# A change to a kernel

A Trainium2 kernel in Tile for eight cores. Each change is traced through the code before it is run; then its result is given, and at the end why.

## The inputs

From the reference program:

~~~python
kernel_name = 'mk_seq_postln_d1_jaxref_r8_237d5a'
~~~

The reference program's inputs, by name, type and shape, before any split over the cores:

~~~text
L0_attn_x: bfloat16 [2, 1024, 512]
L0_attn_wq: bfloat16 [512, 512]
L0_attn_wk: bfloat16 [512, 512]
L0_attn_wv: bfloat16 [512, 512]
L0_attn_wo: bfloat16 [512, 512]
L0_ffn_ln_w: bfloat16 [512]
L0_ffn_gate_w: bfloat16 [1792, 512]
L0_ffn_up_w: bfloat16 [1792, 512]
L0_ffn_down_w: bfloat16 [512, 1792]
~~~

## The kernel

This version passes the check below.

~~~python
from contextlib import ExitStack
import numpy as np
import concourse.bass as bass
from concourse import mybir
BF = mybir.dt.bfloat16
F32 = mybir.dt.float32
I32 = mybir.dt.int32
AF = mybir.ActivationFunctionType
ALU = mybir.AluOpType
AX = mybir.AxisListType
GROUPS = [list(range(8))]
PSUM = bass.MemoryType.PSUM
EPS = 1e-5
NEG = -1e30
SHIFT = 72.0
FLOOR = 74.0
BOUND = 1.05
ROUNDS = ((0, 2), (1, 3))
NW = 256 + 3 * 896
PMASK = (2, 3)
KDMA = (2, 3)
PM_ENG = {"POOL": 0.58, "DVE": 0.34}
CHUNKS = (0, 2, 1, 3)
def input_shard_spec():
    hg = ("core_a", "core_b")
    return {
        "L0_attn_wq": (hg, None),
        "L0_attn_wk": (hg, None),
        "L0_attn_wv": (hg, None),
        "L0_attn_wo": (hg, "hbm"),
        "L0_ffn_ln_w": (hg,),
        "L0_ffn_gate_w": ("hbm", hg),
        "L0_ffn_up_w": ("hbm", hg),
        "L0_ffn_down_w": (hg, "hbm"),
    }
def _tables():
    t = np.arange(1024, dtype=np.float64)
    rows = np.stack([np.cos(t), np.sin(t), -np.sin(t)])
    return np.ascontiguousarray(rows.reshape(3, 8, 128).transpose(2, 0, 1).reshape(128, 24)).astype(np.float32)
class Step:
    def __init__(self, name, eng, dur, deps, fn, acq, rel, lat):
        self.name, self.eng, self.dur, self.deps, self.fn, self.acq, self.rel, self.lat = name, eng, dur, deps, fn, acq, rel, lat
class Plan:
    SYNC = 0.16
    def __init__(self, slots):
        self.slots = dict(slots)
        self.steps = {}
        self.uses = {}
        self.soft = []
        self.bonus = {}
    def add(self, name, eng, dur, deps=(), fn=None, acq=(), rel=(), lat=0.0):
        assert name not in self.steps, name
        eng = eng if isinstance(eng, dict) else {eng: dur}
        for d in deps:
            assert d in self.steps, (name, d)
        self.steps[name] = Step(name, eng, min(eng.values()), tuple(deps), fn, tuple(acq), tuple(rel), lat)
        for k in rel:
            self.uses[k] = self.uses.get(k, 0) + 1
    def order(self):
        steps = list(self.steps.values())
        rank = {}
        users = {s.name: [] for s in steps}
        for s in steps:
            for d in s.deps:
                users[d].append(s.name)
        for a, b in self.soft:
            users[a].append(b)
        left = {s.name: len(users[s.name]) for s in steps}
        before = {s.name: list(s.deps) for s in steps}
        for a, b in self.soft:
            before[b].append(a)
        ready = [s.name for s in steps if not left[s.name]]
        topo = []
        while ready:
            n = ready.pop()
            topo.append(self.steps[n])
            for d in before[n]:
                left[d] -= 1
                if not left[d]:
                    ready.append(d)
        assert len(topo) == len(steps)
        for s in topo:
            rank[s.name] = s.dur + s.lat + self.SYNC + max([rank[u] for u in users[s.name]], default=0.0)
        for n, b in self.bonus.items():
            rank[n] += b
        free_at = {e: 0.0 for s in steps for e in s.eng}
        done, where, tag_of, out = {}, {}, {}, []
        free = dict(self.slots)
        uses = dict(self.uses)
        releases = []
        pending = sorted(steps, key=lambda s: -rank[s.name])
        now = 0.0
        while pending:
            for t, k in [r for r in releases if r[0] <= now]:
                releases.remove((t, k))
                uses[k] -= 1
                if uses[k] == 0:
                    free[tag_of[k]] += 1
            moved = False
            for s in pending:
                engs = [e for e in s.eng if free_at[e] <= now]
                if not engs or any(d not in done for d in s.deps):
                    continue
                e = min(engs, key=lambda e: s.eng[e])
                if any(done[d] + (0.0 if where[d] == e else self.SYNC) > now + 1e-9 for d in s.deps):
                    continue
                need = {}
                for tag, _ in s.acq:
                    need[tag] = need.get(tag, 0) + 1
                if any(free[t] < n for t, n in need.items()):
                    continue
                for tag, k in s.acq:
                    free[tag] -= 1
                    tag_of[k] = tag
                end = now + s.eng[e]
                free_at[e] = end
                done[s.name], where[s.name] = end + s.lat, e
                releases += [(end + self.SYNC, k) for k in s.rel]
                out.append((now, s, e))
                pending.remove(s)
                moved = True
                break
            if not moved:
                nxt = [t for t in free_at.values() if t > now] + [t for t, _ in releases if t > now]
                nxt += [t + d for t in done.values() for d in (0.0, self.SYNC) if t + d > now + 1e-9]
                assert nxt, ("stuck", [s.name for s in pending][:20])
                now = min(nxt)
        return out
def kernel(tc, ins, outs):
    nc = tc.nc
    x = ins["L0_attn_x"]
    wq, wk, wv, wo = (ins["L0_attn_w" + s] for s in "qkvo")
    lnw, gw, uw, dw = (ins["L0_ffn_" + s] for s in ("ln_w", "gate_w", "up_w", "down_w"))
    out = outs[0]
    tab_d = nc.inline_tensor(_tables(), name="rope_tab")
    with ExitStack() as st:
        cst = st.enter_context(tc.tile_pool(name="cst", bufs=1))
        wk_pool = st.enter_context(tc.tile_pool(name="work", bufs=2))
        pp = st.enter_context(tc.tile_pool(name="probs", bufs=6))
        ps_sc = st.enter_context(tc.tile_pool(name="ps_sc", bufs=2, space=PSUM))
        ps_pv = st.enter_context(tc.tile_pool(name="ps_pv", bufs=1, space=PSUM))
        ps_mm = st.enter_context(tc.tile_pool(name="ps_mm", bufs=3, space=PSUM))
        warm = cst.tile([1, 2], F32, name="warm")
        nc.vector.memset(warm[:], 0.0)
        zer = cst.tile([128, 272], BF, name="zer")
        nc.vector.memset(zer[:], 0.0)
        nc.scalar.activation(warm[:, 0:1], warm[:, 1:2], AF.Exp)
        pid = nc.sync.partition_id()
        bat = pid % 2
        xT = [cst.tile([128, 4, 256], BF, name=f"xT{c}") for c in range(4)]
        wqkv_n = cst.tile([128, 3, 512], BF, name="wqkv_n")
        for i, w in enumerate((wq, wk, wv)):
            nc.scalar.dma_start(out=wqkv_n[:, i, :], in_=w[:, :])
        tab = cst.tile([128, 3, 8], F32, name="tab")
        for c in range(4):
            nc.sync.dma_start_transpose(out=xT[c][:], in_=x[bass.ds(bat, 1), c * 256:(c + 1) * 256, :].rearrange("o t f -> (o t) f"))
            if c == 0:
                nc.scalar.dma_start(out=tab[:], in_=tab_d[:, :].rearrange("p (a b) -> p a b", a=3))
        lnw1 = cst.tile([128, 1], BF, name="lnw1")
        nc.scalar.dma_start(out=lnw1[:], in_=lnw[:].rearrange("(p o) -> p o", o=1))
        wsh = cst.tile([128, NW], BF, name="wsh")
        gu_t = cst.tile([128, 2, 896], BF, name="gu_t")
        nc.sync.dma_start_transpose(out=gu_t[:, 0], in_=gw[:, :])
        nc.sync.dma_start_transpose(out=gu_t[:, 1], in_=uw[:, :])
        nc.sync.dma_start_transpose(out=wsh[:, 0:256].rearrange("p (k n) -> p k n", k=2), in_=wo[:, :])
        nc.sync.dma_start_transpose(out=wsh[:, 2048:2944].rearrange("p (k n) -> p k n", k=7), in_=dw[:, :])
        xres = []
        for r, chs in enumerate(ROUNDS):
            n = len(chs)
            t = cst.tile([64 * n, 512], BF, name=f"xres{r}")
            for b in range(2):
                for i, c in enumerate(chs):
                    o = (b * n + i) * 32
                    nc.sync.dma_start(out=t[o:o + 32, :], in_=x[b, bass.ds(pid * 32 + c * 256, 32), :])
            xres.append(t)
        ENG = mybir.EngineType
        st.enter_context(tc.manual_schedule(engines={ENG.PE, ENG.Activation, ENG.DVE, ENG.Pool}))
        ident = cst.tile([128, 128], BF, name="ident")
        nc.gpsimd.memset(ident[:], 1.0)
        nc.gpsimd.affine_select(ident[:], ident[:], pattern=[[1, 128]], compare_op=ALU.is_equal, fill=0.0, base=0, channel_multiplier=-1)
        aug = [cst.tile([128, 2, 2, 8, 32], BF, name=f"aug{i}") for i in range(4)]
        KT = cst.tile([128, 2, 4, 1024], BF, name="KT")
        nc.vector.memset(KT[:].rearrange("p a b c -> p (a b c)"), 0.0)
        V = cst.tile([128, 8, 8, 17], BF, name="V")
        def zero_aug(i):
            nc.gpsimd.memset(aug[i][:].rearrange("p a b h d -> p (a b h d)").bitcast(F32), 0.0)
            nc.gpsimd.memset(aug[i][:, :, 1, :, 16:17], 1.0)
        zero_aug(0)
        nc.gpsimd.memset(V[:, :, :, 16:17], 1.0)
        for i in range(1, 4):
            zero_aug(i)
        mskT = cst.tile([128, 2, 128], BF, name="mskT")
        nc.gpsimd.memset(mskT[:], 0.0)
        nc.gpsimd.affine_select(mskT[:], mskT[:], pattern=[[0, 2], [1, 128]], compare_op=ALU.is_ge, fill=NEG, base=0, channel_multiplier=-1)
        mskP = cst.tile([128, 2, 128], BF, name="mskP")
        nc.gpsimd.memset(mskP[:], 3e38)
        nc.gpsimd.affine_select(mskP[:], mskP[:], pattern=[[0, 2], [1, 128]], compare_op=ALU.is_ge, fill=0.0, base=0, channel_multiplier=-1)
        mskS = cst.tile([128, 2, 128], BF, name="mskS")
        nc.gpsimd.memset(mskS[:], 0.0)
        nc.gpsimd.affine_select(mskS[:], mskS[:], pattern=[[0, 2], [-1, 128]], compare_op=ALU.is_ge, fill=NEG, base=0, channel_multiplier=1)
        identf = cst.tile([128, 128], F32, name="identf")
        nc.gpsimd.tensor_copy(identf[:], ident[:])
        onesf = cst.tile([8, 128], F32, name="onesf")
        nc.gpsimd.memset(onesf[:], 1.0)
        wT = cst.tile([128, 4, 384], BF, name="wT")
        n2 = cst.tile([128, 8, 16], F32, name="n2")
        QTs = [cst.tile([128, 2, 256], BF, name=f"QT{c}") for c in range(4)]
        QAs = [cst.tile([128, 2, 256], BF, name=f"QA{c}") for c in range(2)]
        flag = cst.tile([1, 1], I32, name="flag")
        WT = cst.tile([128, 8, NW], BF, name="WT")
        lw = cst.tile([128, 2], F32, name="lw")
        T = {}
        plan = Plan({"mm": 3, "sc": 2, "pv": 1, "P": 6, "sq": 4, "A": 3})
        add = plan.add
        def copy(e, o, i):
            (nc.scalar.copy if e == "ACT" else nc.vector.tensor_copy)(o, i)
        def ps_tile(tag, shape, dt, name):
            return {"mm": ps_mm, "sc": ps_sc, "pv": ps_pv}[tag].tile(shape, dt, tag=tag, name=name)
        for nm, t in (("w", 2.6), ("x0", 3.45), ("x1", 5.0), ("x2", 6.25), ("x3", 7.5), ("l", 4.0), ("g", 8.6), ("u", 9.75), ("d", 12.0)):
            add("ld_" + nm, "DMA_" + nm, t)
        add("entry", "POOL", 13.9)
        def f(e):
            T["w"] = ps = ps_tile("sc", [128, 4, 4, 128], BF, "ps_w")
            for i in range(3):
                for k in range(4):
                    nc.tensor.transpose(ps[:, i, k, :], wqkv_n[:, i, k * 128:(k + 1) * 128], ident[:])
        add("W", "PE", 1.3, ["ld_w"], f, acq=[("sc", "w")])
        for r in range(2):
            def f(e, r=r):
                copy(e, wT[:, :, r * 128:(r + 1) * 128].rearrange("p k (i m) -> p i k m", i=2),
                     T["w"][:, 0:2].rearrange("p i k (m r) -> p i k m r", r=2)[:, :, :, :, r])
            add(f"We{r}", {"ACT": 0.48, "DVE": 0.6}, 0, ["W"], f, rel=["w"])
        add("We2", {"ACT": 0.48, "DVE": 0.6}, 0, ["W"], lambda e: copy(e, wT[:, :, 256:384], T["w"][:, 2]), rel=["w"])
        for c in range(4):
            tag = "sc" if c == 0 else "mm"
            for j in range(2):
                blk = 2 * c + j
                def f(e, c=c, j=j, blk=blk, tag=tag):
                    T["q", blk] = pq = ps_tile(tag, [128, 512], F32, f"ps_q{blk}")
                    for k in range(4):
                        nc.tensor.matmul(pq[:, 0:384], xT[c][:, k, j * 128:(j + 1) * 128], wT[:, k, :], start=(k == 0), stop=(k == 3))
                add(f"Q{blk}", "PE", 0.77, ["We0", "We1", "We2", f"ld_x{c}"], f, acq=[(tag, f"q{blk}")])
                def f(e, blk=blk):
                    T["A", blk] = wk_pool.tile([128, 256], F32, tag="rotA", bufs=3, name=f"rotA{blk}")
                    nc.scalar.activation(T["A", blk][:], T["q", blk][:, 0:256], AF.Copy, scale=tab[:, 0, blk:blk + 1])
                add(f"A{blk}", "ACT", 0.36, [f"Q{blk}"], f, acq=[("A", f"A{blk}")])
                def f(e, c=c, j=j, blk=blk):
                    pq, A = T["q", blk], T["A", blk]
                    agv = aug[c][:, j].rearrange("p s h d -> p (s h) d")
                    nc.vector.scalar_tensor_tensor(
                        agv[:, :, 0:8], pq[:, 128:256].rearrange("p (m i) -> p m i", i=8), tab[:, 2, blk:blk + 1],
                        A[:, 0:128].rearrange("p (m i) -> p m i", i=8), op0=ALU.mult, op1=ALU.add)
                    nc.vector.scalar_tensor_tensor(
                        agv[:, :, 8:16], pq[:, 0:128].rearrange("p (m i) -> p m i", i=8), tab[:, 1, blk:blk + 1],
                        A[:, 128:256].rearrange("p (m i) -> p m i", i=8), op0=ALU.mult, op1=ALU.add)
                add(f"R{blk}", "DVE", 0.53, [f"A{blk}"], f, rel=[f"q{blk}", f"A{blk}"])
                add(f"V{blk}", {"ACT": 0.16, "DVE": 0.2}, 0, [f"Q{blk}"],
                    lambda e, blk=blk: copy(e, V[:, blk, :, 0:16], T["q", blk][:, 256:384].rearrange("p (h d) -> p h d", h=8)), rel=[f"q{blk}"])
                lo = 0 if c > 1 else 8
                def f(e, c=c, j=j, blk=blk, lo=lo):
                    agv = aug[c][:, j].rearrange("p s h d -> p (s h) d")
                    T["sq", blk] = sq = wk_pool.tile([128, 16, 16], F32, tag="sq", bufs=4, name=f"sq{blk}")
                    (nc.vector if e == "DVE" else nc.gpsimd).tensor_mul(sq[:, lo:, :], agv[:, lo:, 0:16], agv[:, lo:, 0:16])
                add(f"S{blk}", {"POOL": 0.38 if lo else 0.63, "DVE": 0.21 if lo else 0.34}, 0, [f"R{blk}"], f, acq=[("sq", f"sq{blk}")])
                add(f"N{blk}", "DVE", 0.2 if lo else 0.34, [f"S{blk}"],
                    lambda e, blk=blk, lo=lo: nc.vector.tensor_reduce(n2[:, blk, lo:], T["sq", blk][:, lo:, :], axis=AX.X, op=ALU.add),
                    rel=[f"sq{blk}"])
            def f(e, c=c):
                T["k", c] = ps = ps_tile("mm", [128, 2, 256], BF, f"ps_kT{c}")
                for j in range(2):
                    for g in range(2):
                        nc.tensor.transpose(
                            ps[:, g, j * 128:(j + 1) * 128],
                            aug[c][:, j, 1, 4 * g:4 * g + 4, :].rearrange("p h d -> p (h d)"), ident[:])
            add(f"K{c}", "PE", 0.28, [f"R{2 * c}", f"R{2 * c + 1}"], f, acq=[("mm", f"k{c}")])
            if c in KDMA:
                ku = cst.tile([128, 2, 256], BF, name=f"ku{c}")
                add(f"Ku{c}", {"ACT": 0.48, "DVE": 0.33}, 0, [f"K{c}"], lambda e, c=c, ku=ku: copy(e, ku[:], T["k", c][:]), rel=[f"k{c}"])
            for h in range(4):
                if c in KDMA:
                    add(f"Ke{c}_{h}", "SP", 0.55, [f"Ku{c}"],
                        lambda e, c=c, h=h, ku=ku: nc.sync.dma_start(
                            out=KT[32 * h:32 * h + 32, :, h, c * 256:(c + 1) * 256], in_=ku[32 * h:32 * h + 32]), lat=2.3)
                    continue
                add(f"Ke{c}_{h}", {"ACT": 0.48, "DVE": 0.33}, 0, [f"K{c}"],
                    lambda e, c=c, h=h: copy(e, KT[32 * h:32 * h + 32, :, h, c * 256:(c + 1) * 256], T["k", c][32 * h:32 * h + 32]), rel=[f"k{c}"])
        def q_transpose(c, nm):
            ps = ps_tile("mm", [128, 2, 256], BF, f"ps_q{nm}{c}")
            for j in range(2):
                for g in range(2):
                    nc.tensor.transpose(
                        ps[:, g, j * 128:(j + 1) * 128],
                        aug[c][:, j, 0, 4 * g:4 * g + 4, :].rearrange("p h d -> p (h d)"), ident[:])
            return ps
        def add_q(c, nm, dst, deps):
            def f(e):
                T["q" + nm, c] = q_transpose(c, nm)
            add(f"Q{nm}{c}", "PE", 0.28, deps, f, acq=[("mm", f"q{nm}{c}")])
            add(f"Q{nm}e{c}", {"ACT": 0.48, "DVE": 0.33}, 0, [f"Q{nm}{c}"], lambda e: copy(e, dst[:], T["q" + nm, c][:]), rel=[f"q{nm}{c}"])
        def head_mm(o, lhsT, rhs, start):
            nc.tensor.matmul(o, lhsT, rhs, start=start, stop=True, skip_group_check=True)
        def k_ready(c):
            return [f"Ke{c}_{h}" for h in range(4)]
        def rowmax_units(c, j):
            nblk = 2 * c + j + 1
            for k0 in range(0, nblk, 4):
                W = 128 * min(4, nblk - k0)
                for gs in ([(0, 1)] if W <= 256 else [(0,), (1,)]):
                    for p in range(2):
                        yield k0, W, 128 * k0 + W == 128 * nblk, gs, p
        def rowmax_mm(sc, QT, j, k0, W, diag, gs, p):
            n = len(gs)
            v = sc[:, :, 0:n * W].rearrange("p e (g w) -> p e g w", g=n)
            if diag:
                for e in range(2):
                    nc.tensor.matmul(v[:, e, :, W - 128:W], ident[:], mskS[:, 0:n, :], start=True, stop=True, skip_group_check=True)
            for i, g in enumerate(gs):
                for e in range(2):
                    head_mm(v[:, e, i, :], QT[:, g, j * 128:(j + 1) * 128], KT[:, g, 2 * p + e, k0 * 128:k0 * 128 + W], not diag)
            return v
        def rowmax_reduce(mx, v, gs, p):
            nc.vector.tensor_reduce(
                mx[:, gs[0]:gs[0] + len(gs), 2 * p:2 * p + 2].rearrange("p g e -> p e g"), v, axis=AX.X, op=ALU.max)
        def lower(c, j, mx):
            nc.vector.tensor_tensor(
                aug[c][:, j, 0, :, 16], aug[c][:, j, 0, :, 16], mx.rearrange("p g h -> p (g h)"), op=ALU.subtract)
        for c in range(2):
            add_q(c, "a", QAs[c], [f"R{2 * c}", f"R{2 * c + 1}"])
            for j in range(2):
                mx = cst.tile([128, 2, 4], F32, name=f"mx{c}{j}")
                names = []
                for u, unit in enumerate(rowmax_units(c, j)):
                    nm = f"m{c}{j}{u}"
                    def f(e, c=c, j=j, unit=unit, nm=nm):
                        T[nm] = rowmax_mm(ps_tile("sc", [128, 2, 512], F32, nm), QAs[c], j, *unit)
                    cols = len(unit[3]) * unit[1] * 2
                    add("M" + nm, "PE", 0.13 * (1 + unit[2]) + cols / 1950 - 0.1, [f"Qae{c}"] + [n for i in range(c + 1) for n in k_ready(i)], f, acq=[("sc", nm)])
                    add("X" + nm, "DVE", 0.07 + cols / 960, ["M" + nm],
                        lambda e, nm=nm, mx=mx, unit=unit: rowmax_reduce(mx, T[nm], *unit[3:]), rel=[nm])
                    names.append("X" + nm)
                add(f"L{c}{j}", "DVE", 0.08, names, lambda e, c=c, j=j, mx=mx: lower(c, j, mx))
            add_q(c, "b", QTs[c], [f"L{c}0", f"L{c}1"])
        def small(name, shape, dt=F32):
            return cst.tile(shape, dt, name=name)
        kh, km, kd, nq, sd = small("kh", [128, 8]), small("km", [8, 1]), small("kd", [8, 8]), small("nq", [128, 4, 8]), small("sd", [128, 4, 8], I32)
        smx, mn, m1 = small("smx", [128, 2, 2, 8]), small("mn", [128, 1]), small("m1", [1, 1])
        add("B0", "DVE", 0.14, [f"N{b}" for b in range(8)],
            lambda e: nc.vector.tensor_reduce(kh[:], n2[:, :, 8:16].rearrange("p b h -> p h b"), axis=AX.X, op=ALU.max))
        def f(e):
            T["pk"] = ps_tile("mm", [8, 128], F32, "ps_k")
            nc.tensor.transpose(T["pk"][:], kh[:], identf[:])
        add("B1", "PE", 0.2, ["B0"], f, acq=[("mm", "pk")])
        def f(e):
            nc.vector.reduce_max(km[:], T["pk"][:], axis=AX.X)
            nc.vector.tensor_scalar(kd[:], identf[0:8, 0:8], km[:], None, op0=ALU.mult)
        add("B2", "DVE", 0.45, ["B1"], f, rel=["pk"])
        def f(e):
            T["pb"] = ps_tile("mm", [128, 8], F32, "ps_kb")
            nc.tensor.matmul(T["pb"][:], onesf[:], kd[:], start=True, stop=True)
        add("B3", "PE", 0.15, ["B2"], f, acq=[("mm", "pb")])
        def f(e):
            nc.vector.tensor_tensor(nq[:], n2[:, 4:8, 0:8], T["pb"][:].unsqueeze(1).to_broadcast([128, 4, 8]), op=ALU.mult)
            nc.vector.tensor_scalar(sd[:], nq[:].bitcast(I32), 0.5, float(0x1FBD1DF5), op0=ALU.mult, op1=ALU.add)
            for c in (2, 3):
                nc.vector.tensor_scalar(
                    aug[c][:, :, 0, :, 16], sd[:, 2 * c - 4:2 * c - 2, :].bitcast(F32), -BOUND, 4.0 * SHIFT, op0=ALU.mult, op1=ALU.add)
        add("B4", "DVE", 0.6, ["B3"], f, rel=["pb"])
        for c in (2, 3):
            add_q(c, "b", QTs[c], ["B4"])
        for p in range(2):
            def f(e, p=p):
                T["ps", p] = ps = ps_tile("sc", [128, 2, 512], F32, f"ps_s{p}")
                for o in range(8):
                    QT, j, g = QTs[2 + o // 4], o // 2 % 2, o % 2
                    for i in range(2):
                        head_mm(ps[:, i, o * 32:o * 32 + 32], QT[:, g, j * 128:(j + 1) * 128], KT[:, g, 2 * p + i, 0:32], True)
            add(f"B5{p}", "PE", 0.42, ["Qbe2", "Qbe3"] + k_ready(0), f, acq=[("sc", f"ps{p}")])
            add(f"B6{p}", "DVE", 0.6, [f"B5{p}"],
                lambda e, p=p: nc.vector.tensor_reduce(
                    smx[:, p], T["ps", p][:, :, 0:256].rearrange("p e (a k) -> p e a k", k=32), axis=AX.X, op=ALU.max),
                rel=[f"ps{p}"])
        add("B7", "DVE", 0.1, ["B60", "B61"],
            lambda e: nc.vector.tensor_reduce(mn[:], smx[:].rearrange("p a e b -> p (a e b)"), axis=AX.X, op=ALU.min))
        def f(e):
            T["pm"] = ps_tile("mm", [1, 128], F32, "ps_m")
            nc.tensor.transpose(T["pm"][:], mn[:], identf[:])
        add("B8", "PE", 0.15, ["B7"], f, acq=[("mm", "pm")])
        def f(e):
            nc.vector.tensor_reduce(m1[:], T["pm"][:], axis=AX.X, op=ALU.min)
            nc.vector.tensor_scalar(flag[:], m1[:], -4.0 * FLOOR, None, op0=ALU.is_lt)
        add("B9", "DVE", 0.4, ["B8"], f, rel=["pm"])
        def f(e):
            need = nc.values_load(flag[:], engines=[ENG.PE, ENG.DVE], min_val=0, max_val=1)
            with tc.If(need > 0):
                sc = ps_tile("sc", [128, 2, 512], F32, "sc_if")
                mxs = cst_if.tile([128, 2, 2, 4], F32, name="mx_if")
                for c in (2, 3):
                    for j in range(2):
                        for unit in rowmax_units(c, j):
                            rowmax_reduce(mxs[:, min(unit[0], 1)], rowmax_mm(sc, QTs[c], j, *unit), *unit[3:])
                        nc.vector.tensor_max(mxs[:, 0], mxs[:, 0], mxs[:, 1])
                        lower(c, j, mxs[:, 0])
                    nc.vector.tensor_copy(QTs[c][:], q_transpose(c, "f")[:])
        cst_if = cst
        add("IFv", "DVE", 1.5, ["B9"], None)
        add("IF", "PE", 1.7, ["B9"], f, acq=[("sc", "if"), ("mm", "if2")], rel=["if", "if2"])
        add("IFe", "DVE", 0.3, ["IF", "IFv"], None)
        def woT(k):
            return WT[:, :, 0:256].rearrange("p (n h) (a c) -> p h a n c", h=2, a=2)[:, k // 2, k % 2]
        def guT(s, k, i):
            o = 256 + s * 896 + (i % 7) * 128
            return WT[:, 2 * k + i // 7, o:o + 128]
        def dT(i):
            o = 2048 + (i % 7) * 128
            return WT[:].rearrange("p (n h) f -> p h n f", h=2)[:, i // 7, :, o:o + 128]
        def f(e):
            nc.vector.tensor_copy(lw[:, 0:1], lnw1[:])
            nc.vector.tensor_scalar(lw[:, 1:2], lnw1[:], 0.5, None, op0=ALU.mult)
        add("lw", "DVE", 0.2, ["ld_l"], f)
        add("weg", "DVE", 0.33, ["ld_g", "lw"], lambda e: nc.vector.tensor_scalar(wsh[:, 256:1152], gu_t[:, 0], lw[:, 0:1], None, op0=ALU.mult))
        add("weu", "DVE", 0.33, ["ld_u", "lw"], lambda e: nc.vector.tensor_scalar(wsh[:, 1152:2048], gu_t[:, 1], lw[:, 1:2], None, op0=ALU.mult))
        send = [cst.tile([128, 8, len(cs), 32], BF, name=f"send{r}") for r, cs in enumerate(ROUNDS)]
        recv = [cst.tile([128, 8, len(cs), 32], BF, name=f"recv{r}") for r, cs in enumerate(ROUNDS)]
        osb = [[cst.tile([64 * len(cs), 256], BF, name=f"osb{r}{h}") for h in range(2)] for r, cs in enumerate(ROUNDS)]
        gath = [[cst.tile([64 * len(cs), 8, 256], BF, name=f"gath{r}{h}") for h in range(2)] for r, cs in enumerate(ROUNDS)]
        cc_box = []
        def exchange_weights(e):
            cc = cc_box[0]
            inc = cc.remote_dma_broadcast_einops(WT[:], wsh[:], remote_sem=cc.sems[2], repeat="R p f -> S p R f")
            cc.wait_inc(cc.sems[2], inc, acquire=[WT[:]])
        def exchange_in(r):
            cc = cc_box[0]
            inc = cc.remote_dma_broadcast_einops(
                recv[r][:].rearrange("p s c t -> p s (c t)"), send[r][:].rearrange("p s c t -> p s (c t)"),
                remote_sem=cc.sems[r], rearrange="R p S t -> S p R t")
            cc.wait_inc(cc.sems[r], inc, acquire=[recv[r][:]])
        def exchange_out(r, h):
            cc = cc_box[0]
            sem = cc.sems[3 + 2 * r + h]
            inc = cc.remote_dma_broadcast_einops(gath[r][h][:], osb[r][h][:], remote_sem=sem, repeat="R p f -> S p R f")
            cc.wait_inc(sem, inc, acquire=[gath[r][h][:]])
            n = len(ROUNDS[r])
            for i, c in enumerate(ROUNDS[r]):
                for b in range(2):
                    q = nc.scalar if r == len(ROUNDS) - 1 and b else nc.sync
                    o = (b * n + i) * 32
                    q.dma_start(
                        out=out[b, c * 256:(c + 1) * 256, h * 256:(h + 1) * 256].rearrange("(s t) f -> t s f", t=32),
                        in_=gath[r][h][o:o + 32, :, :])
        add("wx", "POOL", 0.1, ["weg", "weu", "ld_d"], exchange_weights, lat=18.5)
        def scores(c, kp, g, ps):
            diag = kp == c
            scs = [ps_tile("sc", [128, 2, 512], F32, f"sc{c}_{kp}_{g}_{p}") for p in ps]
            if diag and c not in PMASK:
                for sc in scs:
                    for e in range(2):
                        nc.tensor.matmul(
                            sc[:, e, :].rearrange("p (a b) -> p a b", a=2)[:, :, 0:128], ident[:], mskT[:],
                            start=True, stop=True, skip_group_check=True)
            for i in range(2):
                kb = 2 * kp + i
                q0 = 128 if (diag and i == 1) else 0
                for p, sc in zip(ps, scs):
                    for e in range(2):
                        head_mm(sc[:, e, i * 256:i * 256 + 256 - q0], KT[:, g, 2 * p + e, kb * 128:kb * 128 + 128], QTs[c][:, g, q0:256], not diag or c in PMASK)
            return scs
        def add_attention(c):
            gate = [f"Qbe{c}"] + (["IF", "IFe"] if c > 1 else [])
            last = None
            exps = T.setdefault("exps", [])
            for kp in [c] + list(range(c)):
                diag = kp == c
                W = 384 if diag else 512
                for g in range(2):
                    for ps in [(0,), (1,)]:
                        nm = f"{c}{kp}{g}{ps[0]}"
                        def f(e, kp=kp, g=g, ps=ps):
                            for p, sc in zip(ps, scores(c, kp, g, ps)):
                                T["s", c, kp, g, p] = sc
                        prev = [T["last_s"]] if "last_s" in T else []
                        T["last_s"] = "s" + nm
                        add("s" + nm, "PE", 0.4 if diag and c in PMASK else 0.66 if diag else 0.53, gate + k_ready(kp) + k_ready(c), f,
                            acq=[("sc", f"s{c}{kp}{g}{p}") for p in ps])
                        for p in ps:
                            key = f"{c}{kp}{g}{p}"
                            def f(e, kp=kp, g=g, p=p, W=W):
                                T["P", c, kp, g, p] = P = pp.tile([128, 2, 512], BF, tag="P", name=f"P{c}_{kp}_{g}_{p}")
                                nc.scalar.activation(P[:, :, 0:W], T["s", c, kp, g, p][:, :, 0:W], AF.Exp, scale=0.25)
                            if exps:
                                plan.soft.append((exps[-1], "e" + key))
                            exps.append("e" + key)
                            add("e" + key, "ACT", 0.05 + 2 * W / 1200, ["s" + nm] + exps[-6:-5], f, acq=[("P", "P" + key)], rel=["s" + key])
                            src = "e" + key
                            if diag and c in PMASK:
                                def mk(e, kp=kp, g=g, p=p):
                                    v = T["P", c, kp, g, p][:].rearrange("p e (a b) -> p e a b", a=2)[:, :, :, 0:128]
                                    if e == "DVE":
                                        nc.vector.tensor_tensor(v, v, mskP[:].unsqueeze(1).to_broadcast([128, 2, 2, 128]), op=ALU.min)
                                    else:
                                        nc.gpsimd.affine_select(v, v, pattern=[[0, 2], [0, 2], [1, 128]], compare_op=ALU.is_ge, fill=0.0, base=0, channel_multiplier=-1)
                                src = "k" + key
                                add(src, PM_ENG, 0, ["e" + key], mk)
                            def f(e, kp=kp, g=g, p=p, diag=diag):
                                P, pv = T["P", c, kp, g, p], T["pv", c]
                                for i in range(2):
                                    for h in range(2):
                                        hd = 4 * g + 2 * p + h
                                        for q in range(2):
                                            if diag and i == 1 and q == 0:
                                                continue
                                            col = i * 256 + (0 if (diag and i == 1) else q * 128)
                                            nc.tensor.matmul(
                                                pv[:, q, hd, :], P[:, h, col:col + 128], V[:, 2 * kp + i, hd, :],
                                                start=False, stop=True, skip_group_check=True)
                            if last is None:
                                def z(e):
                                    T["pv", c] = pv = ps_tile("pv", [128, 2, 8, 17], F32, f"pv{c}")
                                    nc.tensor.matmul(pv[:].rearrange("p a b d -> p (a b d)"), zer[:, 0:128], zer[:], start=True, stop=True, skip_group_check=True)
                                add(f"z{c}", "PE", 0.14, gate + [f"f{d}" for d in CHUNKS[:CHUNKS.index(c)]][-1:], z, acq=[("pv", f"pv{c}")])
                                last = []
                            add("v" + key, "PE", 0.135 if diag else 0.185, [src, f"z{c}", f"V{2 * kp}", f"V{2 * kp + 1}"], f, rel=["P" + key])
                            last.append("v" + key)
            r = [c in cs for cs in ROUNDS].index(True)
            O = cst.tile([128, 2, 8, 16], BF, name=f"O{c}")
            rec = cst.tile([128, 2, 8], F32, name=f"rec{c}")
            def f(e):
                pv = T["pv", c]
                nc.vector.reciprocal(rec[:], pv[:, :, :, 16])
                nc.vector.tensor_tensor(O[:], pv[:, :, :, 0:16], rec[:].unsqueeze(3).to_broadcast([128, 2, 8, 16]), op=ALU.mult)
            add(f"f{c}", "DVE", 0.65, last, f, rel=[f"pv{c}"])
            def f(e):
                T["o", c] = po = ps_tile("mm", [128, 8, 32], BF, f"ps_o{c}")
                for q in range(2):
                    nc.tensor.transpose(po[:, 4 * q:4 * q + 4, :].rearrange("p s t -> p (s t)"), O[:, q].rearrange("p h d -> p (h d)"), ident[:])
            add(f"ft{c}", "PE", 0.14, [f"f{c}"], f, acq=[("mm", f"o{c}")])
            add(f"fe{c}", {"ACT": 0.27, "DVE": 0.2}, 0, [f"ft{c}"],
                lambda e: copy(e, send[r][:, :, ROUNDS[r].index(c), :], T["o", c][:]), rel=[f"o{c}"])
        def stats(ps, T, n, nm):
            sts = wk_pool.tile([128, 6], F32, tag="st" + nm[:1], name="st" + nm)
            nc.vector.bn_stats(sts[0:T], ps)
            mv = wk_pool.tile([128, 2], F32, tag="mv" + nm[:1], name="mv" + nm)
            nc.vector.bn_aggr(mv[0:T], sts[0:T])
            w = wk_pool.tile([128, 4, n], F32, tag="ve" + nm[:1], name="ve" + nm)[0:T]
            v, hv, y, t = (w[:, i, :] for i in range(4))
            for i, (m, e) in enumerate(((1.0, EPS), (1.0 + EPS, EPS * EPS))[0:n]):
                nc.vector.tensor_scalar(v[:, i:i + 1], mv[0:T, 1:2], m, e, op0=ALU.mult, op1=ALU.add)
            nc.vector.tensor_scalar(y.bitcast(I32), v.bitcast(I32), -0.5, float(0x5F3759DF), op0=ALU.mult, op1=ALU.add)
            nc.vector.tensor_scalar(hv, v, -0.5, None, op0=ALU.mult)
            for _ in range(2):
                for i in range(n):
                    nc.vector.scalar_tensor_tensor(t[:, i:i + 1], y[:, i:i + 1], y[:, i:i + 1], hv[:, i:i + 1], op0=ALU.mult, op1=ALU.mult)
                nc.vector.scalar_tensor_tensor(y, t, 1.5, y, op0=ALU.add, op1=ALU.mult)
            return y, mv[0:T, 0:1]
        def add_ffn(r):
            n = len(ROUNDS[r])
            Tn = 64 * n
            last = r == len(ROUNDS) - 1
            W = {}
            add(f"xi{r}", "POOL", 0.1, [f"fe{c}" for c in ROUNDS[r]], lambda e: exchange_in(r), lat=1.75)
            def f(e):
                W["y"] = py = ps_tile("mm", [128, 512], F32, f"ps_y{r}")
                nc.tensor.matmul(py[0:Tn], ident[0:Tn, 0:Tn], xres[r][:], start=True, stop=False)
                for k in range(4):
                    nc.tensor.matmul(py[0:Tn], recv[r][:, 2 * k:2 * k + 2].rearrange("p b c t -> p (b c t)"), woT(k), start=False, stop=(k == 3))
            add(f"y{r}", "PE", 1.35, [f"xi{r}", "wx"], f, acq=[("mm", f"y{r}")])
            def f(e):
                W["r"], W["m"] = stats(W["y"][0:Tn], Tn, 2, f"a{r}")
            add(f"sa{r}", "DVE", 2.52, [f"y{r}"], f)
            nx = [cst.tile([Tn, 256], BF, name=f"nx{r}{h}") for h in range(2)]
            x1 = cst.tile([Tn, 512], BF, name=f"x1{r}")
            nb = cst.tile([Tn, 2], F32, name=f"nb{r}")
            add(f"nb{r}", "DVE", 0.13, [f"sa{r}"],
                lambda e: nc.vector.tensor_scalar(nb[:, 0:1], W["r"][:, 1:2], W["m"], -1.0, op0=ALU.mult, op1=ALU.mult))
            add(f"nxa{r}", "ACT", 0.45, [f"nb{r}"],
                lambda e: nc.scalar.activation(nx[1][:], W["y"][0:Tn, 256:512], AF.Identity, scale=W["r"][:, 1:2], bias=nb[:, 0:1]), rel=[f"y{r}"])
            add(f"nxb{r}", "DVE", 0.45, [f"nb{r}"],
                lambda e: nc.vector.tensor_scalar(nx[0][:], W["y"][0:Tn, 0:256], W["m"], W["r"][:, 1:2], op0=ALU.subtract, op1=ALU.mult), rel=[f"y{r}"])
            add(f"x1{r}", "DVE", 0.72, [f"nxb{r}"],
                lambda e: nc.vector.tensor_scalar(x1[:], W["y"][0:Tn], W["m"], W["r"][:, 0:1], op0=ALU.subtract, op1=ALU.mult), rel=[f"y{r}"])
            def f(e):
                W["t"] = pt = ps_tile("mm", [128, 4, Tn], BF, f"ps_nx{r}")
                for k in range(4):
                    nc.tensor.transpose(pt[:, k, :], nx[k // 2][:, k % 2 * 128:k % 2 * 128 + 128], ident[0:Tn, 0:Tn])
            add(f"nt{r}", "PE", 0.4, [f"nxa{r}", f"nxb{r}"], f, acq=[("mm", f"nt{r}")])
            nxT = cst.tile([128, 4, Tn], BF, name=f"nxT{r}")
            add(f"ne{r}", {"ACT": 0.06 + Tn / 300, "DVE": 0.07 + Tn / 480}, 0, [f"nt{r}"], lambda e: copy(e, nxT[:], W["t"][:]), rel=[f"nt{r}"])
            aT = cst.tile([128, 14, Tn], BF, name=f"aT{r}")
            step = 4 if n == 2 else 7
            mmt = 0.068 if n == 2 else 0.048
            groups = []
            for i0 in range(0, 14, step):
                m = min(step, 14 - i0)
                k_ = f"{r}_{i0}"
                for s, nm in ((0, "g"), (1, "u")):
                    def f(e, s=s, nm=nm, i0=i0, m=m):
                        W[nm, i0] = pg = ps_tile("mm", [128, step, Tn], F32, f"ps_{nm}{r}{i0}")
                        for i in range(m):
                            for k in range(4):
                                nc.tensor.matmul(pg[:, i, :], guT(s, k, i0 + i), nxT[:, k, :], start=(k == 0), stop=(k == 3))
                    add(nm + k_, "PE", mmt * 4 * m, [f"ne{r}", "wx"] + ([f"g{k_}"] if s else []), f, acq=[("mm", nm + k_)])
                def f(e, i0=i0, m=m):
                    W["th", i0] = th = wk_pool.tile([128, step, Tn], F32, tag="th", bufs=3, name=f"th{r}{i0}")
                    nc.scalar.activation(th[:, 0:m], W["g", i0][:, 0:m], AF.Tanh, scale=0.5)
                add("th" + k_, "ACT", 0.05 + m * Tn / 1200, ["g" + k_], f)
                def f(e, i0=i0, m=m):
                    th = W["th", i0]
                    nc.vector.scalar_tensor_tensor(th[:, 0:m], th[:, 0:m], 1.0, W["g", i0][:, 0:m], op0=ALU.add, op1=ALU.mult)
                add("tg" + k_, "DVE", 0.07 + m * Tn / 960, ["th" + k_], f, rel=["g" + k_])
                add("au" + k_, "DVE", 0.07 + m * Tn / 960, ["tg" + k_, "u" + k_],
                    lambda e, i0=i0, m=m: nc.vector.tensor_mul(aT[:, i0:i0 + m, :], W["th", i0][:, 0:m], W["u", i0][:, 0:m]), rel=["u" + k_])
                groups.append((i0, m, k_))
            for gi, (i0, m, k_) in enumerate(groups):
                def f(e, gi=gi, i0=i0, m=m):
                    if gi == 0:
                        W["y2"] = ps_tile("mm", [128, 512], F32, f"ps_y2{r}")
                        nc.tensor.matmul(W["y2"][0:Tn], ident[0:Tn, 0:Tn], x1[:], start=True, stop=False)
                    for i in range(i0, i0 + m):
                        nc.tensor.matmul(W["y2"][0:Tn], aT[:, i, :], dT(i), start=False, stop=(i == 13))
                deps = ["au" + k_, f"x1{r}", "u" + groups[-1][2]] + ([f"d{r}_{gi - 1}"] if gi else [])
                add(f"d{r}_{gi}", "PE", 0.265 * (m + (gi == 0)), deps, f, acq=[("mm", f"y2{r}")] if gi == 0 else [])
            def f(e):
                W["r2"], W["m2"] = stats(W["y2"][0:Tn], Tn, 1, f"b{r}")
                nc.vector.tensor_scalar(nb[:, 1:2], W["r2"], W["m2"], -1.0, op0=ALU.mult, op1=ALU.mult)
            add(f"sb{r}", "DVE", 2.45, [f"d{r}_{len(groups) - 1}"], f)
            add(f"oa{r}", "ACT", 0.45, [f"sb{r}"],
                lambda e: nc.scalar.activation(osb[r][1][:], W["y2"][0:Tn, 256:512], AF.Identity, scale=W["r2"], bias=nb[:, 1:2]), rel=[f"y2{r}"])
            add(f"ob{r}", "DVE", 0.45, [f"sb{r}"],
                lambda e: nc.vector.tensor_scalar(osb[r][0][:], W["y2"][0:Tn, 0:256], W["m2"], W["r2"], op0=ALU.subtract, op1=ALU.mult), rel=[f"y2{r}"])
            add(f"xo{r}0", "POOL", 0.1, [f"ob{r}"], lambda e: exchange_out(r, 0), lat=0.4)
            add(f"xo{r}1", "POOL", 0.1, [f"oa{r}", f"xo{r}0"], lambda e: exchange_out(r, 1), lat=7.5)
        for c in CHUNKS:
            add_attention(c)
        for r in range(len(ROUNDS)):
            add_ffn(r)
        with tc.collective(replica_groups=GROUPS, shared_outs=[t[:] for t in recv + gath[0] + gath[1] + [WT]], sems=7) as cc:
            cc_box.append(cc)
            order = plan.order()
            dm = ps_pv.tile([128, 272], F32, tag="pv", name="dummy")
            for _ in range(10):
                nc.tensor.matmul(dm[:], zer[:, 0:128], zer[:], start=True, stop=True, skip_group_check=True)
            for t, s, e in order:
                if s.fn is not None:
                    s.fn(e)
~~~

## The check

Each version is built for the chip and then run in the instruction-level simulator with its race detector on. The run must end, and the outputs must be finite and agree with the reference within bounds. A version can fail by a data race, a semaphore race, a deadlock, NaN or inf, wrong values, a read of memory that it has not written, or a refusal by the build. The simulator fills memory that was never written with NaN and refuses most reads of bytes that still belong to an earlier tile. Tile gives a tile its slot at its first write; tiles of one tag take their slots in the order in which the code first writes them, while other ready work may be reordered; a deadlock over slots is found when the kernel is built. The race detector takes semaphore waits and drains, with what follows from them, as order. Queue order serves between TensorE's matmuls and transposes, except in the row-tile case below; on another engine it does not order a compute instruction's write after an earlier compute instruction's read, whatever the distance. It also counts as data races, when nothing orders them, two engines on one PSUM bank and 32-partition quadrant, reads included; two matmuls from different row tiles of one tiling mode into one bank and quadrant; and two Pool instructions in which different Q7 cores both read or both write the same 16 partitions, the cores being counted from each operand's start partition. A wait on an engine's compute instruction covers its earlier compute instructions. Most reads of SBUF or PSUM bytes last written under another tensor's name are refused, padding included.

## Change 1, to the kernel above

~~~diff
--- before.py
+++ after.py
@@ -15,12 +15,12 @@
 SHIFT = 72.0
 FLOOR = 74.0
 BOUND = 1.05
-ROUNDS = ((0, 2), (1, 3))
+ROUNDS = ((0, 2), (3, 1))
 NW = 256 + 3 * 896
 PMASK = (2, 3)
 KDMA = (2, 3)
 PM_ENG = {"POOL": 0.58, "DVE": 0.34}
-CHUNKS = (0, 2, 1, 3)
+CHUNKS = (0, 2, 3, 1)
 def input_shard_spec():
     hg = ("core_a", "core_b")
     return {
@@ -37,94 +37,52 @@
     t = np.arange(1024, dtype=np.float64)
     rows = np.stack([np.cos(t), np.sin(t), -np.sin(t)])
     return np.ascontiguousarray(rows.reshape(3, 8, 128).transpose(2, 0, 1).reshape(128, 24)).astype(np.float32)
+ORDER = """
+entry:G W:P lw:D We1:A We2:A We0:A Q0:P Q2:P A0:A V0:A Q4:P R0:D V2:A A2:A S0:D Q6:P N0:D V4:A R2:D A4:A Q1:P weg:D
+V6:A A6:A R4:D Q3:P S2:D A1:A N2:D R6:D Q5:P A3:A V1:D R1:D V3:A Q7:P V5:A R3:D A5:A S3:D K0:P V7:A R5:D A7:A Ke0_2:A
+S5:D K2:P N3:D Ke0_0:A N5:D Ku2:D Ke0_3:A R7:D S6:G Ke2_0:S Qa0:P Ke0_1:A S7:D Qae0:A S4:G K3:P Ke2_2:S N6:D Qa1:P
+Ku3:A N7:D Ke2_1:S Mm001:P S1:G N4:D Qae1:A Mm011:P Ke2_3:S N1:D B0:D Xm001:D Ke3_3:S B1:P K1:P B2:D Ke3_0:S Mm010:P
+Ke1_1:A Xm011:D Ke3_2:S Ke1_3:A B3:P Ke3_1:S B4:D Mm000:P Xm010:D Qb2:P Qb3:P Qbe2:A Qbe3:A Xm000:D L00:D B51:P L01:D
+Ke1_0:D Qb0:P Ke1_2:D B50:P B61:D Qbe0:A Mm107:P Mm103:P B60:D s0000:P B7:D Xm103:D s0001:P e0000:A Xm107:D B8:P weu:D
+Mm117:P e0001:A B9:D s0010:P wx:G Xm117:D IF:P e0010:A IFv:D s0011:P IFe:D s2000:P e0011:A z0:P v0001:P v0010:P
+e2000:A Mm102:P s2210:P Xm102:D v0011:P Mm104:P e2210:A s2101:P Xm104:D v0000:P k2210:G Mm116:P e2101:A f0:D s2011:P
+Mm106:P Xm116:D e2011:A Mm100:P s2201:P Xm106:D Mm114:P Xm100:D e2201:A z2:P s2211:P Xm114:D v2000:P v2210:P k2201:G
+e2211:A s2200:P Mm105:P e2200:A v2201:P k2211:D s2010:P Xm105:D v2211:P k2200:G Mm111:P e2010:A s2001:P Xm111:D
+Mm115:P e2001:A s2111:P Xm115:D v2010:P Mm110:P e2111:A s2110:P Xm110:D v2101:P Mm113:P e2110:A s2100:P Xm113:D
+v2111:P v2011:P e2100:A v2110:P s3301:P Mm112:P e3301:A v2100:P s3300:P Xm112:D v2001:P k3301:G s3010:P e3300:A L11:D
+v2200:P Mm101:P e3010:A f2:D s3111:P ft0:P Xm101:D e3111:A ft2:P s3000:P fe0:D fe2:D z3:P k3300:D v3010:P xi0:G
+e3000:A v3301:P L10:D s3311:P Qb1:P e3311:A v3300:P v3000:P Qbe1:D s3100:P k3311:G s3201:P e3100:A y0:P e3201:A
+s3310:P sa0:D s3001:P e3310:A v3201:P v3111:P e3001:A v3311:P v3100:P k3310:G s3101:P v3310:P e3101:A v3001:P s3210:P
+nb0:D nxb0:D e3210:A x10:D v3101:P s1100:P nxa0:A v3210:P s1001:P e1100:A nt0:P e1001:A s1111:P ne0:D g0_12:P e1111:A
+s3110:P th0_12:A s3011:P e3110:A tg0_12:D g0_4:P e3011:A v3110:P s3200:P th0_4:A v3011:P s3211:P e3200:A tg0_4:D
+u0_4:P e3211:A s1110:P au0_4:D v3211:P s1101:P e1110:A v3200:P u0_12:P e1101:A f3:D s1011:P au0_12:D ft3:P s1000:P
+e1011:A fe3:D z1:P v1100:P v1110:P v1001:P e1000:A v1011:P v1111:P v1101:P s1010:P v1000:P g0_8:P e1010:A v1010:P
+u0_8:P th0_8:A f1:D tg0_8:D ft1:P fe1:D g0_0:P au0_8:D xi1:G u0_0:P th0_0:A tg0_0:D y1:P au0_0:D d0_0:P sa1:D d0_1:P
+d0_2:P nb1:D nxb1:D x11:D d0_3:P sb0:D nxa1:A nt1:P ne1:A g1_8:P ob0:D g1_0:P oa0:A xo00:G th1_8:A xo01:G u1_0:P
+tg1_8:D th1_0:A tg1_0:D g1_4:P au1_0:D u1_4:P th1_4:A tg1_4:D u1_8:P au1_4:D g1_12:P au1_8:D u1_12:P th1_12:A d1_0:P
+tg1_12:D au1_12:D d1_1:P d1_2:P d1_3:P sb1:D ob1:D oa1:A xo10:G xo11:G
+"""
 class Step:
     def __init__(self, name, eng, dur, deps, fn, acq, rel, lat):
         self.name, self.eng, self.dur, self.deps, self.fn, self.acq, self.rel, self.lat = name, eng, dur, deps, fn, acq, rel, lat
 class Plan:
-    SYNC = 0.16
     def __init__(self, slots):
         self.slots = dict(slots)
         self.steps = {}
-        self.uses = {}
-        self.soft = []
-        self.bonus = {}
     def add(self, name, eng, dur, deps=(), fn=None, acq=(), rel=(), lat=0.0):
         assert name not in self.steps, name
         eng = eng if isinstance(eng, dict) else {eng: dur}
         for d in deps:
             assert d in self.steps, (name, d)
         self.steps[name] = Step(name, eng, min(eng.values()), tuple(deps), fn, tuple(acq), tuple(rel), lat)
-        for k in rel:
-            self.uses[k] = self.uses.get(k, 0) + 1
     def order(self):
-        steps = list(self.steps.values())
-        rank = {}
-        users = {s.name: [] for s in steps}
-        for s in steps:
-            for d in s.deps:
-                users[d].append(s.name)
-        for a, b in self.soft:
-            users[a].append(b)
-        left = {s.name: len(users[s.name]) for s in steps}
-        before = {s.name: list(s.deps) for s in steps}
-        for a, b in self.soft:
-            before[b].append(a)
-        ready = [s.name for s in steps if not left[s.name]]
-        topo = []
-        while ready:
-            n = ready.pop()
-            topo.append(self.steps[n])
-            for d in before[n]:
-                left[d] -= 1
-                if not left[d]:
-                    ready.append(d)
-        assert len(topo) == len(steps)
-        for s in topo:
-            rank[s.name] = s.dur + s.lat + self.SYNC + max([rank[u] for u in users[s.name]], default=0.0)
-        for n, b in self.bonus.items():
-            rank[n] += b
-        free_at = {e: 0.0 for s in steps for e in s.eng}
-        done, where, tag_of, out = {}, {}, {}, []
-        free = dict(self.slots)
-        uses = dict(self.uses)
-        releases = []
-        pending = sorted(steps, key=lambda s: -rank[s.name])
-        now = 0.0
-        while pending:
-            for t, k in [r for r in releases if r[0] <= now]:
-                releases.remove((t, k))
-                uses[k] -= 1
-                if uses[k] == 0:
-                    free[tag_of[k]] += 1
-            moved = False
-            for s in pending:
-                engs = [e for e in s.eng if free_at[e] <= now]
-                if not engs or any(d not in done for d in s.deps):
-                    continue
-                e = min(engs, key=lambda e: s.eng[e])
-                if any(done[d] + (0.0 if where[d] == e else self.SYNC) > now + 1e-9 for d in s.deps):
-                    continue
-                need = {}
-                for tag, _ in s.acq:
-                    need[tag] = need.get(tag, 0) + 1
-                if any(free[t] < n for t, n in need.items()):
-                    continue
-                for tag, k in s.acq:
-                    free[tag] -= 1
-                    tag_of[k] = tag
-                end = now + s.eng[e]
-                free_at[e] = end
-                done[s.name], where[s.name] = end + s.lat, e
-                releases += [(end + self.SYNC, k) for k in s.rel]
-                out.append((now, s, e))
-                pending.remove(s)
-                moved = True
-                break
-            if not moved:
-                nxt = [t for t in free_at.values() if t > now] + [t for t, _ in releases if t > now]
-                nxt += [t + d for t in done.values() for d in (0.0, self.SYNC) if t + d > now + 1e-9]
-                assert nxt, ("stuck", [s.name for s in pending][:20])
-                now = min(nxt)
+        engs = {"P": "PE", "A": "ACT", "D": "DVE", "G": "POOL", "S": "SP"}
+        out = []
+        for item in ORDER.split():
+            name, e = item.split(":")
+            assert engs[e] in self.steps[name].eng, item
+            out.append((0.0, self.steps[name], engs[e]))
+        assert len({s.name for _, s, _ in out}) == sum(s.fn is not None or not s.name.startswith("ld_") for s in self.steps.values())
         return out
 def kernel(tc, ins, outs):
     nc = tc.nc
@@ -329,7 +287,18 @@
             for j in range(2):
                 mx = cst.tile([128, 2, 4], F32, name=f"mx{c}{j}")
                 names = []
-                for u, unit in enumerate(rowmax_units(c, j)):
+                for u in range(8 if c == 1 else 0):
+                    nm = f"m{c}{j}{u}"
+                    W = 128 * (2 * c + j + 1)
+                    def f(e, c=c, j=j, u=u, W=W, nm=nm):
+                        T[nm] = ps = ps_tile("mm", [128, 512], F32, nm)
+                        nc.tensor.matmul(ps[:, W - 128:W], ident[:], mskS[:, 0, :], start=True, stop=True, skip_group_check=True)
+                        head_mm(ps[:, 0:W], QAs[c][:, u // 4, j * 128:(j + 1) * 128], KT[:, u // 4, u % 4, 0:W], False)
+                    add("M" + nm, "PE", 0.07 + W / 2100, [f"Qae{c}"] + [n for i in range(c + 1) for n in k_ready(i)], f, acq=[("mm", nm)])
+                    add("X" + nm, "DVE", 0.07 + W / 960, ["M" + nm],
+                        lambda e, nm=nm, mx=mx, u=u, W=W: nc.vector.tensor_reduce(mx[:, u // 4, u % 4:u % 4 + 1], T[nm][:, 0:W], axis=AX.X, op=ALU.max), rel=[nm])
+                    names.append("X" + nm)
+                for u, unit in enumerate(rowmax_units(c, j) if c != 1 else ()):
                     nm = f"m{c}{j}{u}"
                     def f(e, c=c, j=j, unit=unit, nm=nm):
                         T[nm] = rowmax_mm(ps_tile("sc", [128, 2, 512], F32, nm), QAs[c], j, *unit)
@@ -486,8 +455,6 @@
                             def f(e, kp=kp, g=g, p=p, W=W):
                                 T["P", c, kp, g, p] = P = pp.tile([128, 2, 512], BF, tag="P", name=f"P{c}_{kp}_{g}_{p}")
                                 nc.scalar.activation(P[:, :, 0:W], T["s", c, kp, g, p][:, :, 0:W], AF.Exp, scale=0.25)
-                            if exps:
-                                plan.soft.append((exps[-1], "e" + key))
                             exps.append("e" + key)
                             add("e" + key, "ACT", 0.05 + 2 * W / 1200, ["s" + nm] + exps[-6:-5], f, acq=[("P", "P" + key)], rel=["s" + key])
                             src = "e" + key
~~~

### Trace

1. Hunks.
- `ROUNDS` becomes `((0, 2), (3, 1))` and `CHUNKS` `(0, 2, 3, 1)`. This touches xres, send, recv, osb, gath, the output DMAs, and the order of the pv tiles.
- `ORDER` replaces the list scheduler. `order()` now checks only engine membership and the number of names. This touches every slot of mm (3), sc (2), pv (1), P (6), sq (4), rotA (3) and th (3).
- The row maxima of chunk 1 become 16 one-bank units in tag mm, in place of two-bank sc units.
- `plan.soft` and its append are removed.

2. Does the round permutation stay consistent? xres rows are at `o = (b * n + i) * 32`, with i from `enumerate(chs)`. For round 1, i=0 is chunk 3 and i=1 is chunk 1. send uses `ROUNDS[r].index(c)`, giving 3→0 and 1→1. recv flattens `p b c t`, so its row is (b·2+i)·32+t, equal to the xres row. `exchange_out` enumerates `ROUNDS[r]` with the same `o` and stores to `c * 256`. Every user takes the permutation from the same tuple.

3. Do the new units compute the old values? For j=0, W = 128·3 = 384; for j=1, W = 512. The tile [128,512] F32 is 2048 bytes, one bank. The mask matmul with start=True writes columns W-128..W, then `head_mm(ps[:, 0:W], ..., False)` covers 0..W. By the Trainium skill's PSUM page, the first clears the bank's bits and sets those of its columns. The second therefore adds on the diagonal and overwrites elsewhere. The reduction reads only 0:W, all written. For u=0, 3 and 7 the (g,h) is (0,0), (0,3) and (1,3), which matches the old `2 * p + e`. The output `mx[:, g, h:h+1]` is [128,1]; 16 units fill both mx tiles. The operands are legal: bf16 from SBUF for PE, one PSUM input for DVE.

4. `order()` no longer tests dependencies, so could a reader come before its writer? Front part: We1, We2 and We0 precede Q0. N0 N2 N3 N5 N6 N7 N4 N1 precede B0. Ke0 is 2,0,3,1 before Mm001. Ke1 is 1,3,0,2, the last before Mm107. Ku2 precedes Ke2_*, and Ku3 precedes Ke3_*. B4 precedes Qb2 and Qb3. L00 and L01 precede Qb0. The eight KDMA loads precede B4 or sooner, so IF and s2000 find KT written. weg and weu precede wx.

5. L11 needs Xm110..117: they appear as 117, 116, 114, 111, 115, 110, 113, 112, then L11. L10 needs 100..107: 107, 103, 102, 104, 106, 100, 105, 101, then L10. Qb1 follows, then Qbe1, and only later s1100. Qa1 was emitted long before either L, so QAs[1] holds the unlowered queries.

6. mm slots, live tiles at each acquisition. Q6: q2,q4,q6 = 3. R2 frees q2. Q7: q3,q5,q7 = 3, and R3 frees q3 before K0 (q5,q7,k0). R5 frees q5 before K2 (q7,k0,k2). B1, K1: 2. Qb3: k1,qb2,qb3 = 3; Qbe2 and Qbe3 drain before Qb0. Mm107, Mm103: 2. B8 with Mm117: 2, both gone before IF, which needs at most two. Mm106, Mm100 and Mm114 never exceed 2.

7. Could y0 or y2 hold a slot through a full pool? y0 ends at nxa0, before nt0. u0_8, o1, g0_0 stay at 2. y1 with u0_0: 2; then d0_0: y1,y20. nt1 comes after nxa1: 2. g1_8 and g1_0 make 3 with y20; oa0 ends y20 before u1_0, again 3. d1_0 meets g1_12,u1_12: 3. The pool is never asked for a fourth.

8. sc slots. Mm001 and Mm011: 2; Xm001 comes before Mm010, and Xm011 before Mm000. B51, B50: 2, with B61 and B60 both before s0000. s0010 is live at IF, so sc_if makes 2, and e0010 comes before s0011. Middle: s3300,s3010 = 2 and s3100,s3201 = 2. Late: s3200,s3211 = 2, both exps before s1110; s1011,s1000 = 2, and s1010 after e1000. This closes too.

9. P slots were guarded by the list scheduler's `free` count, with `exps[-6:-5]` only limiting the order of the exps; `order()` now enforces neither. By count: after e0011 four, then v0001 and v0010 leave two. In the chunk 2 stretch e2201, e2200, e2001, e2111 and e2110 reach 5. Chunk 3: e3310 reaches 5. Peak: 1100,1001,1111,1110,1101,1011 at e1011 = 6. z1, v1100, v1110 and v1001 follow before e1000, and none of these needs anything emitted later. Six is the limit, not beyond it.

10. pv: z0; v0001 v0010 v0011 v0000; f0; z2. All twelve v2 names precede f2, then z3. The sixteen v3 names end at v3200, then f3, then z1, eight v1 names, then f1. Masked blocks have k before v: k2210/v2210, k2201/v2201, k2211/v2211, k2200/v2200, and likewise 3301, 3300, 3311, 3310. Each mask also precedes its product in `ORDER`.

11. rotA peaks at 2 or 3, sq at 3, and th at 2 (th0_12 with th0_4; th1_8 with th1_0 and later th1_4). The statistics tiles have two slots per tag and two rounds.

12. FFN order: groups 12, 4, 8, 0 in round 0. d0_0 needs au0_0, x10 and u0_12, all earlier. d0_1..3 need au0_4, 8 and 12, also earlier. Round 1: d1_0 follows au1_0 and u1_12, while d1_3 follows au1_12. The start=True identity matmul is in d0_0 and the stop at i=13 is in d0_3, so accumulation order holds in its own bank.

13. Is there a cycle through Pool or across cores? Pool order is wx, masks, xi0, masks, xi1, xo00, xo01, xo10, xo11, the same on every core. The semaphores are 2, 0, 1, 3, 4, 5, 6, one each. A send depends only on work emitted earlier in this common order, local or, through `recv` and `WT`, a peer's, so no core waits on a peer's later step. How `wait_inc` places its wait is not printed, but a Pool wait there would still point only backward.

14. Name count: `ld_*` steps have fn None and are left out of the sum; entry, IFv and IFe are listed. 16 Mm/Xm for chunk 1, 8+12+8+16 attention units and 8 masks are all listed. `bonus`, `uses` and `soft` have no remaining users. Engine letters agree with the dicts (Ke2 and Ke3 on S, k on G or D).

15. Weighing. Dependencies and slots all run forward in one total order, so neither a deadlock nor an unwritten read was found. The riskiest new access is the start=False product over a bank whose mask matmul covers only 128 columns. It is closed by the start=True line directly before it in the same tile. The tightest point for the P slots is e1011, with exactly six P tiles. A pass is forecast.

Verdict before the run: it passes the check (chance of passing: 91 in 100).

### Result

The version passed the check.

## Why change 1 passed

A near version deadlocked:

~~~text
concourse.bass_interp.DeadlockException: Deadlock detected!
Tile ps_qf2_646 (needed by I-587, BassTileConditionalBlock from kernel.py::405) is waiting for a slot of tag 'mm' of pool 'ps_mm' (bufs=3); only 2 of that tag's slots are held (by m113_545, m114_571), but this control-flow block can't start until as many are free as its body uses.
If the tiles on a line above must be live at the same time, raise bufs= for their tag or give some of them another tag.
Core 0, ins I-726, InstTensorReduce from kernel.py::341 deadlocked waiting for instruction I-587, BassTileConditionalBlock from kernel.py::405 to start in instruction I-726
[cut]
~~~

From that version to this one (the hunks that bear on the fault; 2 others are left out):

~~~diff
--- before.py
+++ after.py
@@ -38,15 +38,36 @@
     rows = np.stack([np.cos(t), np.sin(t), -np.sin(t)])
     return np.ascontiguousarray(rows.reshape(3, 8, 128).transpose(2, 0, 1).reshape(128, 24)).astype(np.float32)
+ORDER = """
+entry:G W:P lw:D We1:A We2:A We0:A Q0:P Q2:P A0:A V0:A Q4:P R0:D V2:A A2:A S0:D Q6:P N0:D V4:A R2:D A4:A Q1:P weg:D
+V6:A A6:A R4:D Q3:P S2:D A1:A N2:D R6:D Q5:P A3:A V1:D R1:D V3:A Q7:P V5:A R3:D A5:A S3:D K0:P V7:A R5:D A7:A Ke0_2:A
+S5:D K2:P N3:D Ke0_0:A N5:D Ku2:D Ke0_3:A R7:D S6:G Ke2_0:S Qa0:P Ke0_1:A S7:D Qae0:A S4:G K3:P Ke2_2:S N6:D Qa1:P
+Ku3:A N7:D Ke2_1:S Mm001:P S1:G N4:D Qae1:A Mm011:P Ke2_3:S N1:D B0:D Xm001:D Ke3_3:S B1:P K1:P B2:D Ke3_0:S Mm010:P
+Ke1_1:A Xm011:D Ke3_2:S Ke1_3:A B3:P Ke3_1:S B4:D Mm000:P Xm010:D Qb2:P Qb3:P Qbe2:A Qbe3:A Xm000:D L00:D B51:P L01:D
+Ke1_0:D Qb0:P Ke1_2:D B50:P B61:D Qbe0:A Mm107:P Mm103:P B60:D s0000:P B7:D Xm103:D s0001:P e0000:A Xm107:D B8:P weu:D
+Mm117:P e0001:A B9:D s0010:P wx:G Xm117:D IF:P e0010:A IFv:D s0011:P IFe:D s2000:P e0011:A z0:P v0001:P v0010:P
+e2000:A Mm102:P s2210:P Xm102:D v0011:P Mm104:P e2210:A s2101:P Xm104:D v0000:P k2210:G Mm116:P e2101:A f0:D s2011:P
+Mm106:P Xm116:D e2011:A Mm100:P s2201:P Xm106:D Mm114:P Xm100:D e2201:A z2:P s2211:P Xm114:D v2000:P v2210:P k2201:G
+e2211:A s2200:P Mm105:P e2200:A v2201:P k2211:D s2010:P Xm105:D v2211:P k2200:G Mm111:P e2010:A s2001:P Xm111:D
+Mm115:P e2001:A s2111:P Xm115:D v2010:P Mm110:P e2111:A s2110:P Xm110:D v2101:P Mm113:P e2110:A s2100:P Xm113:D
+v2111:P v2011:P e2100:A v2110:P s3301:P Mm112:P e3301:A v2100:P s3300:P Xm112:D v2001:P k3301:G s3010:P e3300:A L11:D
+v2200:P Mm101:P e3010:A f2:D s3111:P ft0:P Xm101:D e3111:A ft2:P s3000:P fe0:D fe2:D z3:P k3300:D v3010:P xi0:G
+e3000:A v3301:P L10:D s3311:P Qb1:P e3311:A v3300:P v3000:P Qbe1:D s3100:P k3311:G s3201:P e3100:A y0:P e3201:A
+s3310:P sa0:D s3001:P e3310:A v3201:P v3111:P e3001:A v3311:P v3100:P k3310:G s3101:P v3310:P e3101:A v3001:P s3210:P
+nb0:D nxb0:D e3210:A x10:D v3101:P s1100:P nxa0:A v3210:P s1001:P e1100:A nt0:P e1001:A s1111:P ne0:D g0_12:P e1111:A
+s3110:P th0_12:A s3011:P e3110:A tg0_12:D g0_4:P e3011:A v3110:P s3200:P th0_4:A v3011:P s3211:P e3200:A tg0_4:D
+u0_4:P e3211:A s1110:P au0_4:D v3211:P s1101:P e1110:A v3200:P u0_12:P e1101:A f3:D s1011:P au0_12:D ft3:P s1000:P
+e1011:A fe3:D z1:P v1100:P v1110:P v1001:P e1000:A v1011:P v1111:P v1101:P s1010:P v1000:P g0_8:P e1010:A v1010:P
+u0_8:P th0_8:A f1:D tg0_8:D ft1:P fe1:D g0_0:P au0_8:D xi1:G u0_0:P th0_0:A tg0_0:D y1:P au0_0:D d0_0:P sa1:D d0_1:P
+d0_2:P nb1:D nxb1:D x11:D d0_3:P sb0:D nxa1:A nt1:P ne1:A g1_8:P ob0:D g1_0:P oa0:A xo00:G th1_8:A xo01:G u1_0:P
+tg1_8:D th1_0:A tg1_0:D g1_4:P au1_0:D u1_4:P th1_4:A tg1_4:D u1_8:P au1_4:D g1_12:P au1_8:D u1_12:P th1_12:A d1_0:P
+tg1_12:D au1_12:D d1_1:P d1_2:P d1_3:P sb1:D ob1:D oa1:A xo10:G xo11:G
+"""
 class Step:
     def __init__(self, name, eng, dur, deps, fn, acq, rel, lat):
         self.name, self.eng, self.dur, self.deps, self.fn, self.acq, self.rel, self.lat = name, eng, dur, deps, fn, acq, rel, lat
 class Plan:
-    SYNC = 0.16
     def __init__(self, slots):
         self.slots = dict(slots)
         self.steps = {}
-        self.uses = {}
-        self.soft = []
-        self.bonus = {}
     def add(self, name, eng, dur, deps=(), fn=None, acq=(), rel=(), lat=0.0):
         assert name not in self.steps, name
@@ -55,75 +76,12 @@
             assert d in self.steps, (name, d)
         self.steps[name] = Step(name, eng, min(eng.values()), tuple(deps), fn, tuple(acq), tuple(rel), lat)
-        for k in rel:
-            self.uses[k] = self.uses.get(k, 0) + 1
     def order(self):
-        steps = list(self.steps.values())
-        rank = {}
-        users = {s.name: [] for s in steps}
-        for s in steps:
-            for d in s.deps:
-                users[d].append(s.name)
-        for a, b in self.soft:
-            users[a].append(b)
-        left = {s.name: len(users[s.name]) for s in steps}
-        before = {s.name: list(s.deps) for s in steps}
-        for a, b in self.soft:
-            before[b].append(a)
-        ready = [s.name for s in steps if not left[s.name]]
-        topo = []
-        while ready:
-            n = ready.pop()
-            topo.append(self.steps[n])
-            for d in before[n]:
-                left[d] -= 1
-                if not left[d]:
-                    ready.append(d)
-        assert len(topo) == len(steps)
-        for s in topo:
-            rank[s.name] = s.dur + s.lat + self.SYNC + max([rank[u] for u in users[s.name]], default=0.0)
-        for n, b in self.bonus.items():
-            rank[n] += b
-        free_at = {e: 0.0 for s in steps for e in s.eng}
-        done, where, tag_of, out = {}, {}, {}, []
-        free = dict(self.slots)
-        uses = dict(self.uses)
-        releases = []
-        pending = sorted(steps, key=lambda s: -rank[s.name])
-        now = 0.0
-        while pending:
-            for t, k in [r for r in releases if r[0] <= now]:
-                releases.remove((t, k))
-                uses[k] -= 1
-                if uses[k] == 0:
-                    free[tag_of[k]] += 1
-            moved = False
-            for s in pending:
-                engs = [e for e in s.eng if free_at[e] <= now]
-                if not engs or any(d not in done for d in s.deps):
-                    continue
-                e = min(engs, key=lambda e: s.eng[e])
-                if any(done[d] + (0.0 if where[d] == e else self.SYNC) > now + 1e-9 for d in s.deps):
-                    continue
-                need = {}
-                for tag, _ in s.acq:
-                    need[tag] = need.get(tag, 0) + 1
-                if any(free[t] < n for t, n in need.items()):
-                    continue
-                for tag, k in s.acq:
-                    free[tag] -= 1
-                    tag_of[k] = tag
-                end = now + s.eng[e]
-                free_at[e] = end
-                done[s.name], where[s.name] = end + s.lat, e
-                releases += [(end + self.SYNC, k) for k in s.rel]
-                out.append((now, s, e))
-                pending.remove(s)
-                moved = True
-                break
-            if not moved:
-                nxt = [t for t in free_at.values() if t > now] + [t for t, _ in releases if t > now]
-                nxt += [t + d for t in done.values() for d in (0.0, self.SYNC) if t + d > now + 1e-9]
-                assert nxt, ("stuck", [s.name for s in pending][:20])
-                now = min(nxt)
+        engs = {"P": "PE", "A": "ACT", "D": "DVE", "G": "POOL", "S": "SP"}
+        out = []
+        for item in ORDER.split():
+            name, e = item.split(":")
+            assert engs[e] in self.steps[name].eng, item
+            out.append((0.0, self.steps[name], engs[e]))
+        assert len({s.name for _, s, _ in out}) == sum(s.fn is not None or not s.name.startswith("ld_") for s in self.steps.values())
         return out
 def kernel(tc, ins, outs):
~~~

The weak spot is the `tc.If` block. Its body uses two `mm` tiles, `ps_qf2` and `ps_qf3`, through `q_transpose(c, "f")`. By the message, the block cannot start until as many slots are free as its body uses. The plan counts only one, `acq=[("sc", "if"), ("mm", "if2")]`.

In the near version the list scheduler trusted that count. It placed the block while `m113_545` and `m114_571` held two of the three slots, leaving one free. Their releases are DVE reductions. The message shows an `InstTensorReduce`, I-726, waiting for the block I-587 to start; it likely reads one of those two tiles, since the message does not name which. Block and reduction wait on each other, and Tile finds this while building.

This version fixes the sequence in `ORDER`. `Xm103`, `Xm107`, `B9` and `Xm117` all stand before `IF:P`, and the next unit, `Mm102:P`, stands after it. No `mm` tile is held at the block, so three slots are free for two. In `sc` only s0010 is live, leaving one slot for `sc_if`. The deciding rule comes from the message, the counts from the code. The original passing kernel put chunk 1's row maxima in `sc`, so these units never occupied `mm`.

On a chip. No chip run of this version is shown, and a pass in the simulator leaves that open.

The trace in hindsight. Step 6 decided it: "both gone before IF, which needs at most two". Recounted, zero `mm` tiles are held there against two needed.

Step 14 is false in "8+12+8+16 attention units": chunks 0 to 3 give 4+8+12+16, 40 in all.

Step 5's list "107, 103, 102" for L10 is the order of the `Mm` names; in `ORDER`, `Xm103` stands before `Xm107`. All eight reductions still precede `L10`.

Step 11's "rotA peaks at 2 or 3" recounts to 2. Step 9's peak of six P tiles at e1011 is right.

Step 13 left open how `wait_inc` places its wait. By default it executes nothing and holds no engine, so it adds no Pool wait. The pass settles the slot doubts of steps 6 to 11 for this order only. Step 15 named the start=False product as riskiest, though the tighter matter was the block's slots.

To carry over. When a change moves tiles into a tag that a `tc.If` body also uses, count the body's tiles in that tag and the tiles still held where the block stands, rather than the plan's `acq`, and check that every release needed comes before the block.
